# A change to a kernel

A Trainium2 kernel in Tile for eight cores. Each change is traced through the code before it is run; then its result is given, and at the end why.

## The inputs

From the reference program:

~~~python
kernel_name = 'mk_flamingo_gated_d1_seqx_r4_3d3011'
~~~

The reference program's inputs, by name, type and shape, before any split over the cores:

~~~text
x: bfloat16 [4, 512, 512]
ctx_1024: bfloat16 [4, 512, 256]
g_xattn: bfloat16 [1]
g_ffn: bfloat16 [1]
L0_xattn_in_proj_w: bfloat16 [512, 256]
L0_xattn_conv_w: bfloat16 [512, 4]
L0_xattn_conv_b: bfloat16 [512]
L0_xattn_x_proj_w: bfloat16 [48, 512]
L0_xattn_dt_proj_w: bfloat16 [512, 16]
L0_xattn_dt_proj_b: bfloat16 [512]
L0_xattn_A_log: bfloat16 [512, 16]
L0_xattn_D: bfloat16 [512]
L0_ffn_Wr: bfloat16 [32, 512]
L0_ffn_U: bfloat16 [32, 512, 16]
L0_ffn_V: bfloat16 [32, 16, 512]
L0_ffn_attr: bfloat16 [32, 32]
L0_ffn_Wa: bfloat16 [1, 32]
~~~

## The kernel

This version passes the check below.

~~~python
import functools
from types import SimpleNamespace
from concourse import bass, mybir
from concourse.libnrt import (
    TRN2_NUM_CORES_PER_NODE,
    PhysicalAddress,
    get_dma_mask_from_physical,
    logical_to_physical_core_id,
)
from concourse.masks import make_identity
from concourse.kernels.custom_comms.operand import DstId, remote_transfer
F32 = mybir.dt.float32
BF = mybir.dt.bfloat16
ALU = mybir.AluOpType
AF = mybir.ActivationFunctionType
NODE = TRN2_NUM_CORES_PER_NODE
L = 512
NCH = 3
OFF = (0, 256, 384)
WID = (256, 128, 128)
TBS = (128, 64, 64)
N = 16
NH = 4
def input_shard_spec():
    b = ("core_a", "core_b")
    return {
        "x": (b, None, None),
        "ctx_1024": (b, None, None),
        "L0_xattn_dt_proj_w": ("hbm", None),
        "L0_xattn_dt_proj_b": ("hbm",),
        "L0_xattn_A_log": ("hbm", None),
        "L0_xattn_D": ("hbm",),
    }
def _engines(mask, k):
    out, m = 0, 0
    for e in range(16):
        if mask >> e & 1 and m < k:
            out |= 1 << e
            m += 1
    assert m == k, (mask, k)
    return out
@functools.cache
def _plan(node_id_4):
    phys_of = [logical_to_physical_core_id(lg, node_id_4, trn_type="TRN2") for lg in range(NODE)]
    progs = {}
    for lg, ps in enumerate(phys_of):
        base = lg - lg % 8
        rank = lg % 8
        me, mate, root = ps, phys_of[base + (rank ^ 1)], phys_of[base]
        m_mate = get_dma_mask_from_physical(ps, mate)
        e_mate = _engines(m_mate, 8)
        e_self = _engines(get_dma_mask_from_physical(ps, ps) & ~e_mate, 8)
        e_root = _engines(get_dma_mask_from_physical(ps, root), 8)
        progs[ps] = (rank, (me, e_self), (mate, e_mate), (root, e_root))
    return tuple(progs[ph] for ph in range(NODE))
def kernel(tc, ins, outs):
    engines = {mybir.EngineType.PE, mybir.EngineType.Activation, mybir.EngineType.DVE,
               mybir.EngineType.Pool, mybir.EngineType.SP}
    with (
        tc.sbuf_pool(name="const", bufs=1) as cp,
        tc.sbuf_pool(name="work", bufs=6) as wp,
        tc.sbuf_pool(name="small", bufs=2) as sp,
        tc.psum_pool(name="psA", bufs=2) as psA,
        tc.psum_pool(name="psB", bufs=3) as psB,
        tc.psum_pool(name="psY", bufs=1) as psY,
        tc.manual_schedule(engines=engines),
    ):
        _emit(tc, ins, outs[0], cp, wp, sp, psA, psB, psY)
def _emit(tc, ins, out, cp, wp, sp, psA, psB, psY):
    nc = tc.nc
    V, S, G, T, SY = nc.vector, nc.scalar, nc.gpsimd, nc.tensor, nc.sync
    x, ctx = ins["x"], ins["ctx_1024"]
    P = "L0_xattn_"
    n_arms = NODE if _plan(0) == _plan(1) else 4 * NODE
    U32 = mybir.dt.uint32
    def cst(shape, dt, name):
        return cp.tile(shape, dt, name=name)
    def pa(shape, dt=F32):
        return psA.tile(shape, dt, name="pa")
    def pbt(shape, dt=F32):
        return psB.tile(shape, dt, name="pb")
    ctx_s = cst([128, 4, 256], BF, "ctx_s")
    w_s = cst([128, 4, 256], BF, "w_s")
    xp_s = cst([48, 512], BF, "xp_s")
    cw_s = cst([128, 4, 4], BF, "cw_s")
    cb_s = cst([128, 4], BF, "cb_s")
    dtw_s = cst([128, 2, 16], BF, "dtw_s")
    dtb_s = cst([128, 2], BF, "dtb_s")
    al_s = cst([128, 2, 16], BF, "al_s")
    D_s = cst([128, 2], BF, "D_s")
    gx_s = cst([128, 2], BF, "gx_s")
    xz_s = cst([128, 2, 512], BF, "xz_s")
    xr_s = cst([128, NCH, 512], BF, "xr_s")
    U_s = cst([128, 4, 512], BF, "U_s")
    V_s = cst([128, 4, 512], BF, "V_s")
    wr_s = cst([32, 512], BF, "wr_s")
    at_s = cst([32, 32], BF, "at_s")
    wa_s = cst([32, 1], BF, "wa_s")
    scr = nc.dram_tensor("c_rows", [N, L], BF)
    scrB = nc.dram_tensor("b_diag", [128, 4 * 64 * N], BF)
    S.dma_start(out=w_s[:], in_=ins[P + "in_proj_w"][:, :].rearrange("(t p) d -> p t d", p=128))
    SY.dma_start(out=ctx_s[:], in_=ctx[0].rearrange("(t p) d -> p t d", p=128))
    S.dma_start(out=cw_s[:], in_=ins[P + "conv_w"][:, :].rearrange("(t p) k -> p t k", p=128))
    SY.dma_start(out=xp_s[:], in_=ins[P + "x_proj_w"][:, :])
    SY.dma_start(out=dtw_s[:], in_=ins[P + "dt_proj_w"][:, :].rearrange("(t p) k -> p t k", p=128))
    SY.dma_start(out=cb_s[:], in_=ins[P + "conv_b"][:].rearrange("(t p) -> p t", p=128))
    SY.dma_start(out=dtb_s[:], in_=ins[P + "dt_proj_b"][:].rearrange("(t p) -> p t", p=128))
    SY.dma_start(out=al_s[:], in_=ins[P + "A_log"][:, :].rearrange("(t p) k -> p t k", p=128))
    SY.dma_start(out=D_s[:], in_=ins[P + "D"][:].rearrange("(t p) -> p t", p=128))
    warm = cst([128, 512], BF, "warm")
    V.memset(warm[:].bitcast(U32), 0)
    hs = SY.partition_id() % 2
    for t in range(2):
        SY.dma_start(out=xz_s[:, t, :], in_=x[0, bass.ds(hs * 256 + t * 128, 128), :])
    SY.dma_start(out=scrB[:, :].rearrange("p (a f) -> p a f", a=8), in_=warm[:].unsqueeze(1).broadcast_to([128, 8, 512]))
    SY.dma_start(out=wr_s[:], in_=ins["L0_ffn_Wr"][:, :])
    SY.dma_start(out=at_s[:], in_=ins["L0_ffn_attr"][:, :])
    SY.dma_start(out=wa_s[:], in_=ins["L0_ffn_Wa"][:, :].rearrange("o a -> a o"))
    for c in range(NCH):
        SY.dma_start(out=xr_s[:TBS[c], c, :], in_=x[0, bass.ds(hs * TBS[c] + OFF[c], TBS[c]), :])
    Uv = ins["L0_ffn_U"][:, :, :].rearrange("s (t p) r -> p t s r", p=128)
    def load_u(t):
        SY.dma_start(out=U_s[:, t, :].rearrange("p (s r) -> p s r", r=16), in_=Uv[:, t])
    for t in range(4):
        load_u(t)
    ident = cst([128, 128], BF, "ident")
    make_identity(nc, ident[:])
    G.dma_start(out=gx_s[:, 0:1], in_=ins["g_xattn"][:].unsqueeze(0).broadcast_to([128, 1]))
    G.dma_start(out=gx_s[:, 1:2], in_=ins["g_ffn"][:].unsqueeze(0).broadcast_to([128, 1]))
    S.preload_act_table_set("silu_and_others")
    pw = pbt([128, 512])
    for i in range(7):
        T.matmul(pw[:], warm[:, 0:128], warm[:], start=True, stop=True)
    idS = cst([128, 64], BF, "idS")
    G.tensor_tensor(idS[:], ident[:, 0:64], ident[:, 64:128], ALU.add)
    idN = cst([128, 64, NH], BF, "idN")
    G.tensor_copy(idN[:], idS[:].unsqueeze(2).broadcast_to([128, 64, NH]))
    mhalf = cst([128, 2], F32, "mhalf")
    V.memset(mhalf[:], -0.5)
    mone = cst([128, 1], F32, "mone")
    V.memset(mone[:], -1.0)
    eps = cst([128, 1], F32, "eps")
    V.memset(eps[:], 1e-5)
    ncmean = cst([128, 128], BF, "ncmean")
    V.memset(ncmean[:], -1.0 / 512)
    xin = cst([128, 4, 3 + L], BF, "xin")
    V.memset(xin[:, :, 0:3], 0.0)
    Wrc = cst([128, 4, 33], BF, "Wrc")
    V.memset(Wrc[:, :, 32:33], -1.0 / 512)
    big = cst([128, 2], F32, "big")
    V.memset(big[:], 1.0e30)
    hv = V.partition_id() % 2
    hg = G.partition_id() % 2
    Gt0 = cst([128, 8, 512], BF, "Gt0")
    Gt1 = cst([128, 4, 512], BF, "Gt1")
    Gt2 = cst([128, 4, 512], BF, "Gt2")
    Gt = [Gt0[:], Gt1[:], Gt2[:]]
    ctxT = cst([128, 2, 512], BF, "ctxT")
    wT = cst([128, 2, 512], BF, "wT")
    xpT = cst([128, 4, 48], BF, "xpT")
    dtT = cst([16, 2, 128], BF, "dtT")
    W2T = cst([128, 4, 256], BF, "W2T")
    cwf = cst([128, 4, 4], F32, "cwf")
    cbf = cst([128, 4], F32, "cbf")
    cdg = cst([128, 4, 4, 128], BF, "cdg")
    dtbf = cst([128, 2], F32, "dtbf")
    Df = cst([128, 2], F32, "Df")
    tg = cst([128, 2], F32, "tg")
    u = cst([128, 4, L], BF, "u")
    uo = cst([128, 2, L], BF, "uo")
    sz = cst([128, 2, L], BF, "sz")
    xd = cst([N, L], BF, "xd")
    BT = cst([128, 4, N], BF, "BT")
    dgB = cst([128, 4, 2, 64, 8], BF, "dgB")
    dgH = cst([128, 4, 64, NH], BF, "dgH")
    dgG = cst([128, 2, 64, NH], BF, "dgG")
    nA = cst([128, 2, N], F32, "nA")
    delta = cst([128, 2, L], F32, "delta")
    duP = cst([128, 2, 4, 256], BF, "duP")
    G.memset(duP[:].rearrange("p a b c -> p (a b c)").bitcast(U32), 0)
    duT = cst([128, 2, 2, 4, 128], BF, "duT")
    Cb = cst([128, N, L], BF, "Cb")
    mn = cst([128, 2, L], F32, "mn")
    Ddg = cst([128, 2, 128], BF, "Ddg")
    def tr_w(eh):
        q = pa([128, 2, 256], BF)
        for t in range(2):
            for d in range(2):
                T.transpose(q[:, d, t * 128:(t + 1) * 128], w_s[:, 2 * eh + t, d * 128:(d + 1) * 128], ident[:])
        V.tensor_copy(wT[:, :, eh * 256:(eh + 1) * 256], q[:])
    for d in range(2):
        q = pbt([128, 512], BF)
        for t in range(4):
            T.transpose(q[:, t * 128:(t + 1) * 128], ctx_s[:, t, d * 128:(d + 1) * 128], ident[:])
        S.copy(ctxT[:, d, :], q[:])
    tr_w(0)
    G.tensor_copy(cwf[:, 1:4], cw_s[:, 1:4])
    V.tensor_copy(cwf[:, 0:1], cw_s[:, 0:1])
    def mk_cdg(e):
        eng = V if e < 1 else G
        for k in range(4):
            eng.tensor_scalar(cdg[:, e, k, :], ident[:], cwf[:, e, k:k + 1], 1.0, ALU.mult, ALU.mult)
    def in_proj(e):
        q = pbt([128, 512])
        for d in range(2):
            T.matmul(q[:], wT[:, d, e * 128:(e + 1) * 128], ctxT[:, d, :], start=d == 0, stop=d == 1)
        if e == 0:
            S.copy(xin[:, e, 3:], q[:])
        else:
            V.tensor_copy(xin[:, e, 3:], q[:])
    def conv(e):
        q = pbt([128, 512])
        for k in range(4):
            T.matmul(q[:], cdg[:, e, k, :], xin[:, e, k:k + L], start=k == 0, stop=k == 3)
        S.activation(u[:, e, :], q[:], AF.Silu, bias=cbf[:, e:e + 1])
    mk_cdg(0)
    in_proj(0)
    tr_w(1)
    G.tensor_copy(cbf[:], cb_s[:])
    in_proj(1)
    mk_cdg(1)
    mk_cdg(2)
    mk_cdg(3)
    G.tensor_copy(dtbf[:], dtb_s[:])
    G.tensor_copy(Df[:], D_s[:])
    q = pa([128, 4, 48], BF)
    for e in range(4):
        T.transpose(q[:, e, :], xp_s[:, e * 128:(e + 1) * 128], ident[0:48, 0:48])
    S.copy(xpT[:], q[:])
    q = pa([16, 2, 128], BF)
    for e in range(2):
        T.transpose(q[:, e, :], dtw_s[:, e, :], ident[:])
    S.copy(dtT[:], q[:])
    st6 = cst([128, 2, 6], F32, "st6")
    mvz = cst([128, 2, 2], F32, "mvz")
    rz = cst([128, 2], F32, "rz")
    nmz = cst([128, 2], F32, "nmz")
    mrz = cst([128, 2], F32, "mrz")
    sg = cst([128, 2, L], BF, "sg")
    def z_stats(t):
        V.bn_stats(st6[:, t, :], xz_s[:, t, :])
        V.bn_aggr(mvz[:, t, :], st6[:, t, :])
    def z_rstd():
        V.tensor_scalar(rz[:], mvz[:, :, 1], 1e-5, None, ALU.add)
        G.tensor_tensor(rz[:], rz[:], mhalf[:], ALU.pow)
        G.tensor_tensor(mrz[:], mvz[:, :, 0], rz[:], ALU.mult)
        G.tensor_scalar(nmz[:], mrz[:], -1.0, 1.0, ALU.mult, ALU.mult)
    def z_silu(t):
        S.activation(sg[:, t, :], xz_s[:, t, :], AF.Silu, scale=rz[:, t:t + 1], bias=nmz[:, t:t + 1])
    def z_scale(t):
        G.tensor_scalar(sz[:, t, :], sg[:, t, :], tg[:, 0:1], 1.0, ALU.mult, ALU.mult)
    z_stats(0)
    z_stats(1)
    z_rstd()
    in_proj(2)
    conv(0)
    in_proj(3)
    for k in range(2):
        q = pa([128, 2, 256])
        for j in range(2):
            T.matmul(q[:, j, :], xp_s[0:16, (2 * k + j) * 128:(2 * k + j + 1) * 128],
                     dtT[:].rearrange("p a b -> p (a b)"), start=True, stop=True)
        V.tensor_copy(W2T[:, 2 * k:2 * k + 2], q[:])
    S.activation(tg[:], gx_s[:], AF.Tanh)
    z_silu(0)
    conv(1)
    for e in range(2):
        G.tensor_scalar(Ddg[:, e, :], ident[:], Df[:, e:e + 1], 1.0, ALU.mult, ALU.mult)
    conv(2)
    z_silu(1)
    conv(3)
    S.preload_act_table_set("natural_log_exp_and_others")
    pd = {}
    H = [slice(0, 256), slice(256, 512)]
    def dt_mm(e):
        pd[e] = pa([128, L])
        for k in range(3):
            T.matmul(pd[e][:], W2T[:, k, e * 128:(e + 1) * 128], u[:, k, :], start=k == 0, stop=False, skip_group_check=True)
    def dt_mm_last(e):
        for c in range(2):
            T.matmul(pd[e][:, H[c]], W2T[:, 3, e * 128:(e + 1) * 128], u[:, 3, H[c]], start=False, stop=True, skip_group_check=True)
    def sp_min(e, sl, eng=V):
        eng.tensor_scalar(mn[:, e, sl], pd[e][:, sl], dtbf[:, e:e + 1], 60.0, ALU.add, ALU.min)
    def sp_act(e, sl):
        S.activation(mn[:, e, sl], mn[:, e, sl], AF.Exp)
        S.activation(mn[:, e, sl], mn[:, e, sl], AF.Ln, bias=1.0)
    sixty = cst([128, 1], F32, "sixty")
    G.memset(sixty[:], 60.0)
    s_b = cst([128, 2], F32, "s_b")
    G.tensor_scalar(s_b[:], dtbf[:], -1.0, 60.0, ALU.mult, ALU.add)
    def sp_relu(e, sl):
        S.activation(mn[:, e, sl], pd[e][:, sl], AF.Relu, scale=-1.0, bias=s_b[:, e:e + 1])
    def sp_act2(e, sl):
        S.activation(mn[:, e, sl], mn[:, e, sl], AF.Exp, scale=-1.0, bias=sixty[:])
        S.activation(mn[:, e, sl], mn[:, e, sl], AF.Ln, bias=1.0)
    def sp_max(e, sl):
        V.scalar_tensor_tensor(delta[:, e, sl], pd[e][:, sl], dtbf[:, e:e + 1], mn[:, e, sl], ALU.add, ALU.max)
    def mk_du(e, c, eng, hr):
        blk = slice(0, 4) if c is None else slice(2 * c, 2 * c + 2)
        sl = slice(0, L) if c is None else H[c]
        eng.tensor_tensor(
            duP[:, e, blk].rearrange("p i (q k) -> p i q k", k=64)[:, :, 0:4:3, :],
            delta[:, e, sl].rearrange("p (i h k) -> p i h k", h=2, k=64),
            u[:, bass.ds(hr * 2 + e, 1), sl].rearrange("p o (i h k) -> p (o i) h k", h=2, k=64), ALU.mult)
    qT = {}
    def tr_duT(e, c, al=pbt):
        qT[(e, c)] = q = al([128, 2, 2, 128], BF)
        for i in range(2):
            for h in range(2):
                T.transpose(q[:, h, i, :], duP[:, e, 2 * c + i, h * 128:(h + 1) * 128], ident[:])
    def cp_duT(e, c, eng):
        eng(duT[:, e, :, 2 * c:2 * c + 2], qT.pop((e, c))[:])
    def mk_dgH(c):
        for lb in range(2 * c, 2 * c + 2):
            V.tensor_tensor(dgH[:, lb], idN[:], BT[:, lb, 0:NH].unsqueeze(1).broadcast_to([128, 64, NH]), ALU.mult)
    def mk_dgG():
        for lb in range(2):
            G.tensor_tensor(dgG[:, lb], idN[:], BT[:, lb, NH:2 * NH].unsqueeze(1).broadcast_to([128, 64, NH]), ALU.mult)
    def diag(lb, n0, n1):
        if n1 <= NH:
            return dgH[:, lb, :, n0:n1]
        if n1 <= 2 * NH and lb < 2:
            return dgG[:, lb, :, n0 - NH:n1 - NH]
        return dgB[:, lb, n0 // 8, :, n0 % 8:n0 % 8 + n1 - n0]
    dt_mm(0)
    dt_mm_last(0)
    q = pbt([128, 4, N])
    for lb in range(4):
        for e in range(4):
            T.matmul(q[:, lb, :], u[:, e, lb * 128:(lb + 1) * 128], xpT[:, e, 16:32], start=e == 0, stop=e == 3)
    px16 = pbt([N, L])
    for e in range(4):
        T.matmul(px16[:], xpT[:, e, 32:48], u[:, e, :], start=e == 0, stop=e == 3)
    dt_mm(1)
    dt_mm_last(1)
    sp_min(0, H[0])
    sp_act(0, H[0])
    sp_min(0, H[1])
    V.tensor_copy(BT[:], q[:])
    for hf in range(2):
        SY.dma_start(
            out=bass.AP(tensor=scrB, offset=hf * 64 * 4 * 64 * N, ap=[[4 * 64 * N + 8, 64], [512, 8], [1, 8]]),
            in_=BT[hf * 64:(hf + 1) * 64].rearrange("p b (h n) -> p (b h) n", h=2))
    mk_dgH(0)
    S.activation(nA[:], al_s[:], AF.Exp)
    G.tensor_scalar(nA[:], nA[:], -1.0, 1.0, ALU.mult, ALU.mult)
    S.copy(xd[:], px16[:])
    sp_act(0, H[1])
    SY.dma_start(out=scr[:, :], in_=xd[:])
    def ld_diag(lb0, lb1, h):
        SY.dma_start(
            out=dgB[:, lb0:lb1, h].rearrange("p b l n -> p b (l n)"),
            in_=scrB[:, :].rearrange("p (b h f) -> p b h f", b=4, h=2)[:, lb0:lb1, h])
    def ld_c(n0, n1, sl):
        SY.dma_start(out=Cb[:, n0:n1, sl], in_=scr[n0:n1, sl].unsqueeze(0).broadcast_to([128, n1 - n0, sl.stop - sl.start]))
    ld_c(0, 4, H[0])
    ld_diag(0, 2, 1)
    ld_diag(2, 3, 1)
    ld_c(4, 8, H[0])
    ld_c(8, 12, slice(0, 384))
    ld_c(12, N, slice(0, 384))
    ld_diag(3, 4, 1)
    ld_diag(2, 4, 0)
    ld_c(0, 8, H[1])
    ld_c(8, N, slice(384, L))
    sp_max(0, H[0])
    mk_du(0, 0, V, hv)
    mk_dgH(1)
    G.tensor_copy(uo[:], u[:, bass.ds(hg * 2, 2), :])
    mk_dgG()
    for t in range(2):
        z_scale(t)
    SY.dma_start(out=V_s[:], in_=ins["L0_ffn_V"][:, :, :].rearrange("s r h -> (s r) h").rearrange("(t p) h -> p t h", p=128))
    units = [(0, n, 2, 0, 256) for n in range(0, 8, 2)]
    units += [(0, n, 1, 0, 384) for n in range(8, N)]
    units += [(1, n, 2, 0, 256) for n in range(0, N, 2)]
    units += [(0, n, 4, 256, 384) for n in range(0, 8, 4)]
    units += [(1, n, 4, 256, 384) for n in range(0, N, 4)]
    units += [(e, n, 4, 384, 512) for e in range(2) for n in range(0, N, 4)]
    NU = len(units)
    pbs, dAs, hcs = {}, {}, {}
    a0 = cst([128, 2, 2, N], F32, "a0")
    a0h = cst([128, 2, 2, N], BF, "a0h")
    hA = [cst([128, 8 + 8 * e, 256], BF, f"hA{e}") for e in range(2)]
    hD = cst([128, 8, 384], BF, "hD")
    dC = cst([128, 8, 128], F32, "dC")
    fresh = set()
    hC = [[cdg[:].rearrange("p a b c -> p (a b) c"), xin[:].rearrange("p a b -> p (a b)")[:, 0:N * 128].rearrange("p (a b) -> p a b", a=N)],
          [cst([128, N, 128], BF, f"hC1{k}")[:] for k in range(2)]]
    dH = [cst([128, 2, 8, 128], F32, "dH0"), cst([128, 2, N, 128], F32, "dH1")]
    def hid(e, n0, n1, lo):
        if lo > 256 or (lo and (e or n0 < 8)):
            return hC[e][OFF.index(lo) - 1][:, n0:n1, :]
        if e == 0 and n0 >= 8:
            return hD[:, n0 - 8:n1 - 8, :]
        return hA[e][:, n0:n1, :]
    dn = cst([128, 2, 2, N], F32, "dn")
    def carry_dn(e):
        V.tensor_tensor(dn[:, e], nA[:, e, :].unsqueeze(1).broadcast_to([128, 2, N]),
                        delta[:, e, OFF[1]:L:128].unsqueeze(2).broadcast_to([128, 2, N]), ALU.mult)
    def carry_a(e):
        S.activation(a0[:, e], dn[:, e], AF.Exp)
    def carry(e, k, n0, n1):
        lo = 0 if k == 0 or (e == 0 and n0 >= 8) else OFF[1]
        V.tensor_tensor(a0h[:, e, k, n0:n1], a0[:, e, k, n0:n1], hid(e, n0, n1, lo)[:, :, OFF[k + 1] - 1 - lo], ALU.mult)
    def cut_at(e, *cols):
        st = cols[1] - cols[0] if len(cols) > 1 else 1
        S.copy(delta[:, e, cols[0]:cols[-1] + 1:st], big[:, 0:len(cols)])
        fresh.update((e, col) for col in cols)
    def b_mm(i):
        e, n, cnt, lo, hi = units[i]
        w = hi - lo
        pbs[i] = q = pbt([128, 512])
        qv = q[:, 0:cnt * w].rearrange("p (j l) -> p j l", j=cnt)
        for lb in range(lo // 128, hi // 128):
            for h in range(2):
                o = lb * 128 - lo + h * 64
                if cnt == 1:
                    T.matmul(q[:, o:o + 64], duT[:, e, h, lb, :], diag(lb, n, n + 1).rearrange("p l n -> p (l n)"), start=True, stop=True)
                else:
                    T.matmul(qv[:, :, o:o + 64], duT[:, e, h, lb, :], diag(lb, n, n + cnt).rearrange("p l n -> p n l"),
                             start=True, stop=lo == 0, skip_group_check=True)
        if lo:
            T.matmul(qv[:, :, 0], ident[:], a0h[:, e, OFF.index(lo) - 1, n:n + cnt], start=False, stop=True, skip_group_check=True)
    def exps(i):
        e, n, cnt, lo, hi = units[i]
        if lo:
            return
        if cnt == 1:
            dAs[i] = d = wp.tile([128, 512], F32, name="dA", bufs=5)
            S.activation(d[:, 0:hi], delta[:, e, 0:hi], AF.Exp, scale=nA[:, e, n:n + 1])
        else:
            dAs[i] = d = wp.tile([128, 512], F32, name="dA", bufs=5)
            assert e == 0 or (1, 0) in fresh
            for j in range(2):
                S.activation(d[:, H[j]], delta[:, e, H[0]], AF.Exp, scale=nA[:, e, n + j:n + j + 1])
    def exps_hi(e, n):
        assert (e, 384) in fresh and (e == 0 or (e, 256) in fresh)
        S.activation(dH[e][:, :, n, :], delta[:, e, H[1]].rearrange("p (c l) -> p c l", c=2), AF.Exp, scale=nA[:, e, n:n + 1])
    def exps_c2(n):
        assert (0, 384) in fresh
        S.activation(dC[:, n - 8, :], delta[:, 0, OFF[2]:L], AF.Exp, scale=nA[:, 0, n:n + 1])
    def zero0(n):
        V.memset(dH[0][:, 0, n:n + 4, 0], 0.0)
        if n:
            fresh.add((0, 256))
    def scan(i):
        e, n, cnt, lo, hi = units[i]
        q = pbs.pop(i)
        w = hi - lo
        h = hid(e, n, n + cnt, lo).rearrange("p j l -> p (j l)")
        if lo == 0:
            d = dAs.pop(i)[:, 0:cnt * w]
        elif e == 0 and n >= 8:
            d = dC[:, n - 8:n - 4, :].rearrange("p j l -> p (j l)")
        else:
            assert (e, lo) in fresh or i == 20
            d = dH[e][:, OFF.index(lo) - 1, n:n + 4, :].rearrange("p j l -> p (j l)")
        for sl in H if e == 0 and cnt == 2 else [slice(0, cnt * w)]:
            V.tensor_tensor_scan(h[:, sl], d[:, sl], q[:, sl], 0.0, ALU.mult, ALU.add)
    def hcm(i):
        e, n, cnt, lo, hi = units[i]
        w = hi - lo
        hcs[i] = t = wp.tile([128, 512], BF, name="hc", bufs=6)
        G = nc.vector if i in (19, 25, NU - 1) else nc.gpsimd
        G.tensor_tensor(t[:, 0:cnt * w].rearrange("p (j l) -> p j l", j=cnt), hid(e, n, n + cnt, lo), Cb[:, n:n + cnt, lo:hi], ALU.mult)
    pys = {}
    left = {}
    def parts(i):
        e, n, cnt, lo, hi = units[i]
        return [(e, k) for k in range(NCH) if lo <= OFF[k] < hi]
    for i in range(NU):
        for ek in parts(i):
            left[ek] = left.get(ek, 0) + units[i][2]
    done_py = []
    def y_begin(e, c):
        if e == 0:
            t = psY.tile([128, L], F32, name="py0")
            T.matmul(t[:], Ddg[:, e, :], uo[:, e, :], start=True, stop=False, skip_group_check=True)
            for k in range(NCH):
                pys[(0, k)] = t[:, OFF[k]:OFF[k] + WID[k]]
            pys["all"] = t
        else:
            w = WID[c]
            t = psY.tile([128, w], F32, name="py1")
            T.matmul(t[:], Ddg[:, e, :], uo[:, e, OFF[c]:OFF[c] + w], start=True, stop=False, skip_group_check=True)
            pys[(e, c)] = t[:]
    def y_mm(i):
        e, n, cnt, lo, hi = units[i]
        w = hi - lo
        t = hcs.pop(i)
        ek = parts(i)
        for k in ek:
            if k not in pys:
                y_begin(*k)
            left[k] -= cnt
            if left[k] == 0:
                done_py.append(k)
        dst = pys["all"][:, lo:hi] if len(ek) > 1 else pys[ek[0]]
        for j in range(cnt):
            T.matmul(dst, ident[:], t[:, j * w:(j + 1) * w], start=False, stop=left[ek[0]] == 0 and j == cnt - 1, skip_group_check=True)
    y2 = [cst([128, 2, 2, TBS[c]], BF, f"y2_{c}") for c in range(NCH)]
    yr = [cst([128, 4, TBS[c]], BF, f"yr_{c}") for c in range(NCH)]
    o_s = cst([128, NCH, 512], BF, "o_s")
    yc = mn[:, 0, :]
    def y_cp(c):
        assert left[(0, c)] == 0
        S.copy(yc[:, OFF[c]:OFF[c] + WID[c]], pys[(0, c)])
    def y_end0(c):
        sl = slice(OFF[c], OFF[c] + WID[c])
        G.tensor_tensor(
            y2[c][:, :, 0, :], yc[:, sl].rearrange("p (b l) -> p b l", b=2),
            sz[:, 0, sl].rearrange("p (b l) -> p b l", b=2), ALU.mult)
    def y_end(e, c):
        assert left[(e, c)] == 0
        sl = slice(OFF[c], OFF[c] + WID[c])
        V.tensor_tensor(
            y2[c][:, :, e, :], pys[(e, c)].rearrange("p (b l) -> p b l", b=2),
            sz[:, e, sl].rearrange("p (b l) -> p b l", b=2), ALU.mult)
    WrT = cst([128, 4, 32], BF, "WrT")
    UM = cst([128, 512], BF, "UM")
    Uc = cst([128, 4, 512], BF, "Uc")
    awb = cst([128, 32], F32, "awb")
    xrT = cst([128, NCH, 4, 128], BF, "xrT")
    def set_wr():
        q = pa([128, 4, 32], BF)
        for t in range(4):
            T.transpose(q[:, t, :], wr_s[:, t * 128:(t + 1) * 128], ident[0:32, 0:32])
        S.copy(WrT[:], q[:])
    def set_wrc():
        q = pa([128, 4, 32])
        for t in range(4):
            T.matmul(q[:, t, :], ident[:], WrT[:, t, :], start=True, stop=False)
            for k in range(4):
                T.matmul(q[:, t, :], ncmean[:], WrT[:, k, :], start=False, stop=k == 3)
        S.copy(Wrc[:, :, 0:32], q[:])
    um = {}
    def set_um(k):
        if k == 0:
            um["q"] = pa([128, 512])
        for t in range(2 * k, 2 * k + 2):
            T.matmul(um["q"][:], ncmean[:], U_s[:, t, :], start=t == 0, stop=t == 3)
        if k:
            S.copy(UM[:], um["q"][:])
    def set_uc(t):
        V.tensor_tensor(Uc[:, t, :], U_s[:, t, :], UM[:], ALU.add)
    atT = cst([32, 32], BF, "atT")
    def set_at():
        q = pa([32, 32], BF)
        T.transpose(q[:], at_s[:], ident[0:32, 0:32])
        S.copy(atT[:], q[:])
    def set_aw():
        q = pa([128, 32])
        T.matmul(q[:], wa_s[:].broadcast_to([32, 128]), atT[:], start=True, stop=True)
        S.activation(awb[:], q[:], AF.Exp, scale=-1.0)
        S.activation(awb[:], awb[:], AF.Ln, bias=1.0)
        S.activation(awb[:], awb[:], AF.Exp, scale=-1.0)
        G.tensor_scalar(awb[:], awb[:], 0.2, 1.0, ALU.mult, ALU.mult)
    def set_xrT(c):
        tp = TBS[c]
        q = pa([128, 4, 128], BF)
        for t in range(4):
            T.transpose(q[:, t, 0:tp], xr_s[:tp, c, t * 128:(t + 1) * 128], ident[:tp, :tp])
        S.copy(xrT[:, c, :, 0:tp], q[:, :, 0:tp])
    def ffn(c):
        st = {}
        last = c == NCH - 1
        al = pbt if last else pa
        tp = TBS[c]
        def s0a():
            st["ps"] = ps = al([128, 33])[:tp]
            for t in range(4):
                T.matmul(ps, xrT[:, c, t, 0:tp], Wrc[:, t, :], start=t == 0, stop=False, skip_group_check=True)
        def s0b():
            st["px"] = px = psY.tile([128, 512], F32, name="px")[:tp]
            T.matmul(px, ident[:tp, :tp], xr_s[:tp, c, :], start=True, stop=False, skip_group_check=True)
        def s0c():
            if last:
                st["ph"] = psY.tile([128, 512], F32, name="py0")[:tp]
            else:
                st["ph"] = pa([128, 512])[:tp]
            for t in range(4):
                T.matmul(st["ph"], xrT[:, c, t, 0:tp], Uc[:, t, :], start=t == 0, stop=False, skip_group_check=True)
        def s1():
            ps, ph = st["ps"], st["ph"]
            def add_h():
                for t in range(4):
                    T.matmul(ph, yr[c][:, t, :], Uc[:, t, :], start=False, stop=t == 3, skip_group_check=True)
            for t in range(4):
                T.matmul(ps, yr[c][:, t, :], Wrc[:, t, :], start=False, stop=t == 3, skip_group_check=True)
            if c == 1:
                add_h()
                s0b()
            px = st["px"]
            for t in range(4):
                T.matmul(px[:, t * 128:(t + 1) * 128], yr[c][:, t, :], ident[:], start=False, stop=t == 3, skip_group_check=True)
            if c != 1:
                add_h()
        def tile(shape, dt, name, **kw):
            return sp.tile([128] + shape, dt, name=name, **kw)[:tp]
        def s2():
            nm = tile([1], F32, "nm")
            st["m8"] = m8 = tile([8], F32, "m8")
            sd = tile([32], F32, "sd")
            if last:
                S.copy(nm, st["ps"][:, 32:33])
            V.max(m8, st["ps"][:, 0:32])
            V.tensor_scalar(sd, st["ps"][:, 0:32], m8[:, 0:1], None, ALU.subtract)
            if not last:
                S.copy(nm, st["ps"][:, 32:33])
            sq = tile([512], BF, "sq", bufs=1)
            ssq = tile([1], F32, "ssq")
            S.activation(sq, st["px"], AF.Square, bias=nm, accum_out=ssq)
            st["r"] = r = tile([1], F32, "r")
            lv = tile([1], F32, "lv")
            S.activation(lv, ssq, AF.Ln, scale=1.0 / 512, bias=eps[:tp])
            S.activation(r, lv, AF.Exp, scale=-0.5)
            st["ex"] = ex = tile([32], F32, "ex")
            st["Z"] = Z = tile([1], F32, "Z")
            S.activation(ex, sd, AF.Exp, scale=r, accum_out=Z)
            st["rt"] = rt = tile([1], F32, "rt")
            S.activation(rt, r, AF.Copy, scale=tg[:tp, 1:2])
            if c:
                st["x1"] = x1 = tile([512], F32, "x1")
                S.copy(x1, st["px"])
        def s2b():
            st["phs"] = phs = tile([512], BF, "phs", bufs=1)
            S.copy(phs, st["ph"])
        def s3():
            em = tile([32], F32, "em")
            sm = tile([1], F32, "sm")
            V.scalar_tensor_tensor(em, st["ps"][:, 0:32], st["m8"][:, 1:2], st["ex"], ALU.is_ge, ALU.mult, accum_out=sm)
            st["sm"], st["em"] = sm, em
            if c:
                mk_w(em)
                s3b()
            else:
                k1()
                s3b()
                k2()
                k4()
                k5()
                emk = tile([32], F32, "emk")
                V.tensor_scalar(emk, em, st["num"], st["rr"], ALU.mult, ALU.mult)
                mk_w(emk)
        def s3b():
            jk = tile([32], F32, "jk")
            st["ga"] = ga = tile([1], F32, "ga")
            V.scalar_tensor_tensor(jk, st["em"], 1.0, awb[:tp], ALU.mult, ALU.mult, accum_out=ga)
        def mk_w(em):
            st["w"] = w = tile([512], BF, "w")
            for k in range(2 if last else 1):
                ws = H[k] if last else slice(0, 512)
                ns = (ws.stop - ws.start) // 16
                (V if c else G).tensor_tensor(
                    w[:, ws].rearrange("p (s r) -> p s r", r=16),
                    (st["ph"] if c else st["phs"])[:, ws].rearrange("p (s r) -> p s r", r=16),
                    em[:, ws.start // 16:ws.start // 16 + ns].unsqueeze(2).broadcast_to([tp, ns, 16]), ALU.mult)
        def s4():
            if last:
                st["wv"], st["pv"] = [], [(pbt([128, 256])[:tp], H[j]) for j in range(2)]
                for k in range(2):
                    q = pa([128, 2, 128], BF)[:, :, 0:tp]
                    for m in range(2):
                        T.transpose(q[:, m, :], st["w"][:, (2 * k + m) * 128:(2 * k + m + 1) * 128], ident[:tp, :tp])
                    wv = sp.tile([128, 2, 128], BF, name="wv")[:, :, 0:tp]
                    S.copy(wv, q)
                    st["wv"].append(wv)
                return
            q = pa([128, 4, 128], BF)[:, :, 0:tp]
            for m in range(4):
                T.transpose(q[:, m, :], st["w"][:, m * 128:(m + 1) * 128], ident[:tp, :tp])
            st["wv"] = wv = sp.tile([128, 4, 128], BF, name="wv")[:, :, 0:tp]
            S.copy(wv, q)
        def k1():
            st["den"] = den = tile([1], F32, "den")
            V.tensor_scalar(den, st["Z"], 1e-8, st["sm"], ALU.mult, ALU.add)
        def k2():
            st["rd"] = rd = tile([1], F32, "rd")
            V.reciprocal(rd, st["den"])
        def k4():
            st["num"] = num = tile([1], F32, "num")
            V.tensor_scalar(num, st["den"], 0.9, st["ga"], ALU.mult, ALU.add)
        def k5():
            st["rr"] = rr = tile([1], F32, "rr")
            V.tensor_scalar(rr, st["rd"], st["rd"], st["rt"], ALU.mult, ALU.mult)
        def k6():
            st["k"] = k = tile([1], F32, "k")
            V.tensor_tensor(k, st["num"], st["rr"], ALU.mult)
        def s4b():
            wv = st["wv"]
            if last:
                for k in range(2):
                    for pv, sl in st["pv"]:
                        for m in range(2):
                            T.matmul(pv, wv[k][:, m, :], V_s[:, 2 * k + m, sl], start=k == m == 0, stop=k == m == 1, skip_group_check=True)
            elif c:
                pv = pa([128, 512])[:tp]
                for m in range(4):
                    T.matmul(pv, wv[:, m, :], V_s[:, m, :], start=m == 0, stop=m == 3)
                st["pv"] = [(pv, slice(0, 512))]
            else:
                for m in range(4):
                    T.matmul(st["px"], wv[:, m, :], V_s[:, m, :], start=False, stop=m == 3, skip_group_check=True)
        def s5():
            if c == 0:
                S.copy(o_s[:tp, c, :], st["px"])
                return
            for pv, sl in st["pv"]:
                V.scalar_tensor_tensor(o_s[:tp, c, sl], pv, st["k"], st["x1"][:, sl], ALU.mult, ALU.add)
        return SimpleNamespace(**{f.__name__: f for f in (s0a, s0b, s0c, s1, s2, s2b, s3, s4, k1, k2, k4, k5, k6, s4b, s5)})
    with tc.collective(replica_groups=[list(range(8))], shared_outs=[t[:] for t in yr + [Gt0, Gt1, Gt2]], sems=2 * NCH + 1) as cc:
        def send(c):
            for arm in tc.SwitchCoreId([mybir.EngineType.Pool], n=n_arms):
                rank, me, mate, root = _plan(arm.node_id_4 & 1)[arm.pa.phys]
                h = rank % 2
                ts = []
                for (dst, eng), blk in ((me, h), (mate, 1 - h)):
                    pad = PhysicalAddress.from_phys(dst)
                    ts.append(remote_transfer(
                        dst_ids=[DstId(rid=pad.rid, pnc=pad.pnc)], dma_engine_mask=eng,
                        remote_sem=cc.sems[c].sem,
                        src=y2[c][:, blk, :, :], dst=yr[c][:, 2 * h:2 * h + 2, :]))
                cc.remote_dma_fused(ts)
        def recv(c):
            cc.wait_inc(cc.sems[c], 16, acquire=[yr[c][:]])
        def gather(c, parts):
            tp = TBS[c]
            for arm in tc.SwitchCoreId([mybir.EngineType.Pool, mybir.EngineType.SP], n=n_arms):
                rank, me, mate, root = _plan(arm.node_id_4 & 1)[arm.pa.phys]
                pad = PhysicalAddress.from_phys(root[0])
                for sl, sem in parts:
                    cc.remote_dma_fused([remote_transfer(
                        dst_ids=[DstId(rid=pad.rid, pnc=pad.pnc)], dma_engine_mask=root[1],
                        remote_sem=cc.sems[sem].sem,
                        src=o_s[:tp, c, sl], dst=Gt[c][:, rank, sl] if tp == 128 else Gt[c][(rank % 2) * 64:(rank % 2) * 64 + 64, rank // 2, sl])])
                if rank == 0:
                    for sl, sem in parts:
                        cc.wait_inc(cc.sems[sem], 64, acquire=[Gt[c][:, :, sl]])
                        for h in range(2 if tp == 128 else 1):
                            SY.dma_start(
                                out=out[:, OFF[c] + h * 128:OFF[c] + (h + 1) * 128, sl].rearrange("b p f -> p b f"),
                                in_=Gt[c][:, h::2, sl] if tp == 128 else Gt[c][:, :, sl])
        f0, f1, f2 = ffn(0), ffn(1), ffn(2)
        side = {}
        def at(i, fn, *a):
            side.setdefault(i, []).append((fn, a))
        FL = slice(0, 512)
        at(1, sp_relu, 1, FL)
        at(1, sp_act2, 1, FL)
        at(5, sp_max, 1, FL)
        at(5, carry_dn, 1)
        at(3, carry_a, 0)
        at(3, cut_at, 0, 384)
        at(6, mk_du, 1, None, V, hv)
        at(7, tr_duT, 1, 0, pa)
        at(8, cp_duT, 1, 0, S.copy)
        at(8, carry_a, 1)
        at(8, cut_at, 1, 0)
        at(8, cut_at, 1, 256, 384)
        at(9, tr_duT, 1, 1, pa)
        at(10, cp_duT, 1, 1, S.copy)
        for n in range(8):
            at(10 + n, exps_hi, 0, n)
            at(24 + n // 2, exps_c2, 8 + n)
        for n in range(N):
            at(min(17 + n // 2, 23), exps_hi, 1, n)
        at(5, set_wr)
        at(5, set_at)
        at(8, set_wrc)
        at(8, set_aw)
        for c in range(NCH):
            at(11 + 2 * c, set_xrT, c)
        at(12, set_um, 0)
        at(12, set_um, 1)
        for t in range(4):
            at(16 + t // 2, set_uc, t)
        at(20, zero0, 0)
        at(21, zero0, 4)
        at(14, carry, 0, 0, 0, 8)
        at(20, carry, 1, 0, 0, 16)
        at(23, carry, 0, 1, 0, 8)
        at(23, carry, 0, 1, 8, 16)
        at(26, carry, 1, 1, 0, 16)
        at(17, f0.s0a)
        at(18, f0.s0b)
        at(19, f0.s0c)
        at(22, y_end, 1, 0)
        at(22, send, 0)
        at(24, recv, 0)
        at(24, f0.s1)
        at(24, f0.s2)
        at(24, f0.s2b)
        at(25, f0.s3)
        at(26, f0.s4)
        at(26, f1.s0c)
        at(27, f0.s4b)
        at(27, f0.s5)
        at(27, y_end, 1, 1)
        at(27, send, 1)
        at(29, gather, 0, [(FL, 3)])
        at(28, f1.s0a)
        at(29, recv, 1)
        at(29, f1.s1)
        at(30, f1.s2)
        at(31, f1.s3)
        at(32, f1.k1)
        at(33, f1.k2)
        at(33, f2.s0c)
        tr_duT(0, 0)
        cp_duT(0, 0, V.tensor_copy)
        sp_max(0, H[1])
        b_mm(0)
        exps(0)
        carry_dn(0)
        scan(0)
        hcm(0)
        mk_du(0, 1, V, hv)
        b_mm(1)
        exps(1)
        exps(2)
        tr_duT(0, 1)
        cp_duT(0, 1, S.copy)
        b_mm(2)
        exps(3)
        early = (carry, carry_a, zero0, cut_at, cp_duT, exps_hi, exps_c2)
        done = 0
        for i in range(1, NU):
            for k in done_py:
                if k[0] == 0:
                    y_cp(k[1])
                    at(i + 1, y_end0, k[1])
            done_py.clear()
            if i + 3 < NU:
                exps(i + 3)
            for fn, a in side.get(i, ()):
                if fn in early:
                    fn(*a)
            if i + 2 < NU:
                b_mm(i + 2)
            for fn, a in side.get(i, ()):
                if fn not in early:
                    fn(*a)
            scan(i)
            hcm(i)
            lag = 4 if i < 12 else 3 if i < 18 else 1 if i in (20, 26) else 2
            while done <= i - lag:
                y_mm(done)
                done += 1
        f2.s0a()
        f2.s0b()
        y_mm(NU - 2)
        f1.s4()
        y_mm(NU - 1)
        y_end(1, 2)
        send(2)
        f1.k4()
        f1.k5()
        f1.k6()
        f1.s4b()
        f1.s5()
        recv(2)
        gather(1, [(slice(0, 512), 4)])
        f2.s1()
        f2.s2()
        f2.s3()
        f2.k1()
        f2.k2()
        f2.s4()
        f2.k4()
        f2.k5()
        f2.k6()
        f2.s4b()
        f2.s5()
        gather(2, [(H[0], 5), (H[1], 6)])
~~~

## The check

Each version is built for the chip and then run in the instruction-level simulator with its race detector on. The run must end, and the outputs must be finite and agree with the reference within bounds. A version can fail by a data race, a semaphore race, a deadlock, NaN or inf, wrong values, a read of memory that it has not written, or a refusal by the build. The simulator fills memory that was never written with NaN and refuses most reads of bytes that still belong to an earlier tile. Tile gives a tile its slot at its first write; tiles of one tag take their slots in the order in which the code first writes them, while other ready work may be reordered; a deadlock over slots is found when the kernel is built.

## Change 1, to the kernel above

~~~diff
--- before.py
+++ after.py
@@ -789,23 +789,21 @@
         at(22, send, 0)
         at(24, recv, 0)
         at(24, f0.s1)
-        at(24, f0.s2)
-        at(24, f0.s2b)
-        at(25, f0.s3)
-        at(26, f0.s4)
-        at(26, f1.s0c)
-        at(27, f0.s4b)
-        at(27, f0.s5)
-        at(27, y_end, 1, 1)
-        at(27, send, 1)
-        at(29, gather, 0, [(FL, 3)])
-        at(28, f1.s0a)
-        at(29, recv, 1)
-        at(29, f1.s1)
-        at(30, f1.s2)
-        at(31, f1.s3)
-        at(32, f1.k1)
-        at(33, f1.k2)
+        at(25, f0.s2)
+        at(25, f0.s2b)
+        at(26, f0.s3)
+        at(28, f0.s4)
+        at(28, f1.s0c)
+        at(29, f0.s4b)
+        at(29, f0.s5)
+        at(28, y_end, 1, 1)
+        at(28, send, 1)
+        at(31, gather, 0, [(FL, 3)])
+        at(29, f1.s0a)
+        at(30, recv, 1)
+        at(30, f1.s1)
+        at(31, f1.s2)
+        at(33, f1.s3)
         at(33, f2.s0c)
         tr_duT(0, 0)
         cp_duT(0, 0, V.tensor_copy)
@@ -843,17 +841,20 @@
                     fn(*a)
             scan(i)
             hcm(i)
-            lag = 4 if i < 12 else 3 if i < 18 else 1 if i in (20, 26) else 2
+            lag = 4 if i < 12 else 3 if i < 18 else 1 if i in (20, 26) else 3 if i > 27 else 2
             while done <= i - lag:
                 y_mm(done)
                 done += 1
         f2.s0a()
         f2.s0b()
+        y_mm(NU - 3)
         y_mm(NU - 2)
         f1.s4()
         y_mm(NU - 1)
         y_end(1, 2)
         send(2)
+        f1.k1()
+        f1.k2()
         f1.k4()
         f1.k5()
         f1.k6()
~~~

### Trace

1. The diff, in order.
 - Hunk 1 moves the FFN side calls: f0.s2 and s2b 24→25, f0.s3 25→26, f0.s4 and f1.s0c 26→28, f0.s4b and f0.s5 27→29, y_end(1,1) and send(1) 27→28, gather(0) 29→31, f1.s0a 28→29, recv(1) and f1.s1 29→30, f1.s2 30→31, f1.s3 31→33. It touches tags pa, px and py1, the small-pool tiles, `yr_1`, `y2_1`, and sems 0, 1 and 3.
 - Hunk 1 also drops f1.k1 and f1.k2 from the side table.
 - Hunk 2 makes the `y_mm` lag 3 for i > 27. It touches `hc`, py0, py1, `done_py` and `left`.
 - Hunk 2 adds `y_mm(NU - 3)` after the loop.
 - Hunk 2 adds f1.k1 and f1.k2 after send(2), on Vector (`den`, `rd`).

2. Unit numbering: 0-3 are (0,n,2,0,256), 4-11 are (0,n,1,0,384), 12-19 are (1,n,2,0,256), 20-21 are (0,n,4,256,384), 22-25 are (1,n,4,256,384), 26-29 are e=0 over 384..512, and 30-33 are e=1 over 384..512. So NU is 34 and the last trip of `for i in range(1, NU)` is i=33.

3. Moved PSUM users: does tag pa (two slots) close a cycle? Its writers in order from trip 17 on are f0.ps (17), f0.ph (19), f0.s4's q (28), f1.ph (28), f1.ps (29), f1.s4's q, f1.s4b's pv and f2.s4's two q tiles. f0.ph is last read by `S.copy(phs, st["ph"])` at 25, and f0.ps by f0.s3 at 26, because f0's `mk_w` reads `phs`. Both precede 28. f1.ps reuses q's slot after `S.copy(wv, q)` at 28. f1.s3 at 33 is the last reader of f1.ph and f1.ps, ahead of f1.s4. No writer waits on a later reader.

4. Tag px has one slot. f0's px is last read by f0.s5 at 29, where the side list holds f0.s4b and then f0.s5. f1's px is first written in f1.s1 at 30 through `s0b()`, and last read by `S.copy(x1, st["px"])` at 31. f2.s0b follows the loop. This order closes the question.

5. Tag py1: `y_end(1, 1)` at 28 asserts `left[(1, 1)] == 0`. At i=26 the lag is 1, so units through 25 are done, and unit 25 is the last of (1,1). The next py1 tile begins at `y_mm(30)`, now at i=33. It is safe.

6. Exchange for c=1: send(1) at 28 reads `y2_1`, both e halves. Key (0,1) finishes at `y_mm(21)`, i=23. `y_cp(1)` comes at 24 and `y_end0(1)` at 25, and the e=1 half is written at 28 just ahead of send. recv(1) at 30 precedes f1.s1 in its list. gather(0) at 31 follows f0.s5 at 29. It now comes after recv(1), but every core's send(1) precedes both and waits for no gather, so no cross-core cycle forms.

7. f1.k1 reads `Z` (31) and `sm` (33). Both precede its new place, and k2 precedes k5, which reads `rd`. f1.k4 needs `den` from k1 and `ga` from s3b at 33. All are written first.

8. The new lag, by hand. After i=26, `done` is 26. At i=27 the bound is 25, so nothing is issued. At i=28 the bound is again 25. Then i=29 issues 26, i=30 issues 27, i=31 issues 28, i=32 issues 29 and i=33 issues 30. Units 31, 32 and 33 remain, and the three tail calls issue exactly those. Live `hc` tiles peak at four against `bufs=6`. The accumulation itself is complete.

9. Does anything hang on the trip at which a `y_mm` is issued? It does: `done_py.append(k)` in `y_mm`, consumed at the top of the next trip by
 `y_cp(k[1])` and `at(i + 1, y_end0, k[1])`.
 Key (0,2) is fed by units 26-29 alone. Units 4-11 end at 384, so `lo <= OFF[k] < hi` excludes k=2. `left[(0,2)]` starts at 16 and reaches 0 in `y_mm(29)`.

10. In the old schedule `y_mm(29)` runs at i=31, the top of i=32 emits `y_cp(2)` and registers `y_end0(2)` at 33, and trip 33 runs it. In the new one `y_mm(29)` runs at i=32. The top of i=33 emits `y_cp(2)` and executes `at(34, y_end0, 2)`. No trip 34 exists, and the tail never consults `side`. `y_end0(2)` is therefore never emitted.

11. Does another line write those bytes? `y_end0` writes `y2[c][:, :, 0, :]`, and `y_end(e, c)` writes `y2[c][:, :, e, :]`. The tail calls only `y_end(1, 2)`, which fills index 1. `y2_2` is a const-pool tile `[128, 2, 2, 64]` with its own name, and no memset or other call covers index 0. Half the tile stays unwritten.

12. Who reads it? `send(2)` in the tail uses `src=y2[c][:, blk, :, :]`, covering both e indices. Each core's two transfers thus carry 64 unwritten columns of each block into `yr_2`, and f2.s1 multiplies them. The simulator's NaN fill would next reach f2.s1's matmuls, but the read by send(2) comes first.

13. The py0 reuse is checked for an earlier fault. f2.s0c at 33 writes the new py0 after `y_cp(2)` at the top of the same trip, the old tile's last reader, so the slot turns over in order. The assertion in `y_cp` holds, as `left[(0,2)]` is 0.

14. Weighing: slots, semaphores, c=0, c=1 and the tail sums all close. One fault is certain on every schedule: the dropped `y_end0(2)` leaves `y2_2[:, :, 0, :]` unwritten and `send(2)` reads it. The forecast is a read of never-written memory; a report as NaN is the nearest alternative naming of the same fault.

Verdict before the run: it reads memory that it has not written, or goes out of bounds (chance of passing: 3 in 100).

### Result

The version read memory that it had not written, or went out of bounds.

~~~text
concourse.bass_interp.WorkerFailure: Worker process crashed during simulation: 1 (exit code 1), 2 (exit code 1), 5 (exit code 1), 6 (exit code 1), 7 (exit code 1), 8 (exit code 1)
Worker 1 raised RuntimeError: Attempt to read data for sbuf tensor y2_2_434 (id: 84) accessed memory that's partially uninitialized
(The other workers' errors are in this exception's `raised`, and on stderr.)
~~~

## Trying a fix

Steps 9 to 12 found this fault. The uninitialized `y2_2_434` is the tile `y2_2`, whose index 0 only `y_end0(2)` writes; lag 3 registers that call for trip 34, past the last trip 33. A repair must emit it before `send(2)`; capping the registered trip does so and keeps the lag.

~~~diff
--- before.py
+++ after.py
@@ -828,5 +828,5 @@
                 if k[0] == 0:
                     y_cp(k[1])
-                    at(i + 1, y_end0, k[1])
+                    at(min(i + 1, NU - 1), y_end0, k[1])
             done_py.clear()
             if i + 3 < NU:
~~~

At trip 33 the cap registers `y_end0(2)` before that trip reads its side list, and after `y_cp(2)` is emitted. The list runs it on Pool, well before `send(2)`, so both e halves of `y2_2` are written. Chunks 0 and 1 keep their trips. No tile or slot is added. The remaining risk is a fault hidden in the moved FFN calls; their pa, px and py1 orders close, so passing is likely. Chance of passing: 90 in 100.

The patched version passed the check.

The pass confirms the cap at trip 33 as a cure in the simulator; the patched version was not run on a chip. It brings no wait beyond those of the call it restores, and keeps lag 3 and every moved call. It gives up the one-trip gap between `y_cp(2)` and `y_end0(2)`, now both emitted in one trip. A tail call of `y_end0(2)` ahead of `send(2)` would be another place.

## Why change 1 failed

By the code, `side` emits only what is filed under a trip that the loop still reaches and still looks up. Before the change, `y_mm(29)` at i=31 led the top of trip 32 to file `y_end0(2)` under 33, the last trip, with no trip to spare.

A chip would be harmed: by the code half of what `send(2)` carries is whatever the SBUF held, and it feeds f2.

The trace in hindsight. Step 10 decided it, with step 9's count of (0, 2) and step 11's search for another writer. The forecast's first choice, a read of unwritten memory ahead of any NaN, was right. Step 1 wrongly lists sem 0 among what hunk 1 touches: only `send(0)` and `recv(0)` use it, and neither moved. That slip did not bear on the verdict. The patched version's pass agrees with how steps 3 to 8 and 13 closed the slots, the tail sums and the c=0 and c=1 exchanges, and no second fault showed.

To carry over. When a change delays the step that triggers a deferred call in an unrolled schedule, compute the trip index the call is now filed under and compare it with the last trip that consults the table; then check whether the call's output has another writer before its reader.
